# A change to a kernel

A Trainium2 kernel in raw Bass. Each change is traced through the code before it is run; then its result is given, and at the end why.

## The inputs

From the reference program:

~~~python
kernel_name = 'mk_early_fusion_d1_tok_img768_r4_755968'
~~~

The reference program's inputs, by name, type and shape:

~~~text
x: float32 [32, 64, 64, 3]
txt: float32 [32, 32, 192]
L0_tok_W: float32 [768, 192]
L0_tok_b: float32 [192]
L0_tok_pos_emb: float32 [16, 192]
L0_attn_Wq: float32 [192, 192]
L0_attn_bq: float32 [192]
L0_attn_Wk: float32 [192, 192]
L0_attn_bk: float32 [192]
L0_attn_Wv: float32 [192, 192]
L0_attn_bv: float32 [192]
L0_attn_Wo: float32 [192, 192]
L0_attn_bo: float32 [192]
L0_ffn_gate_w: float32 [8, 192]
L0_ffn_w13: float32 [8, 1024, 192]
L0_ffn_w2: float32 [8, 192, 512]
L0_ffn_norm_w: float32 [8, 192]
~~~

## The kernel

This version passes the check below. Parts that the changes do not touch are left out, as marked.

~~~python
from contextlib import ExitStack
import numpy as np
import concourse.bass as bass
from concourse import mybir
F32 = mybir.dt.float32
BF16 = mybir.dt.bfloat16
U32 = mybir.dt.uint32
ALU = mybir.AluOpType
ACT = mybir.ActivationFunctionType
AX = mybir.AxisListType
P = 128
B, IMG, PATCH, CH = 32, 64, 16, 3
NPATCH = (IMG // PATCH) ** 2
PDIM = PATCH * PATCH * CH
PK = PDIM // P
NTXT = 32
S = NPATCH + NTXT
D = 192
D0, D1 = P, D - P
HEADS, HD = 12, 16
HG = HEADS // 4
NT = B // 2
HALF = 64
N = B * S
E, H = 8, 512
MH = H // P
CAP = -(-5 * 2 * N // (4 * E))
CC, CR = 4, CAP // 4
ROW = D + E + 2
W_COL, ID_COL, RMS_COL = D, D + E, D + E + 1
SPP = E * CAP // P
FAR = 1.0e5
LN_EPS, RMS_EPS = 1e-5, 1e-6
assert CAP == 480 and N == 1536
def shape_constants():
    c = {}
    half = D // 2
# ... lines 38 to 45 left out
    for lo in (0, HALF):
# ... lines 47 to 51 left out
    c["mask"] = np.tile(mask, (1, HEADS))
    live = np.zeros(P, bool)
    live[:S] = live[HALF:HALF + S] = True
    experts = np.tile(np.arange(E, dtype=np.float32), (P, 1))
# ... lines 56 to 64 left out
    before = (np.arange(P)[:, None] < np.arange(P)[None, :]) & live[:, None]
# ... lines 66 to 73 left out
SMALL = SPARE0 + SPP
PEEL = 6
STEPS = {"B": 1, "C": 1, "R1": 3, "R2": 8}
def build(nc, patches, txt, posb, tokb, tokw, wqkv, wo, gate, w13, w2, normw,
          rope, mask, small, order, ident, out):
    slots = nc.dram_tensor("slots", (E * CAP, ROW), F32, kind="Internal").ap()
    fused = nc.dram_tensor("patch_tokens", (B * NPATCH, D), F32, kind="Internal").ap()
    with ExitStack() as ctx:
        def sb(name, shape, dt=F32):
            return ctx.enter_context(nc.sbuf_tensor(name, shape, dt))
        def sem(name):
            return ctx.enter_context(nc.semaphore(name))
        ident_sb = sb("ident_sb", [P, P])
# ... lines 87 to 90 left out
        order_sb = sb("order_sb", [P, 2 * P], BF16)
# ... lines 92 to 96 left out
        wqkv0_sb = sb("wqkv0_sb", [P, 3 * D])
        wqkv1_sb = sb("wqkv1_sb", [D1 + 1, 3 * D])
        wo0_sb = sb("wo0_sb", [P, D])
        wo1_sb = sb("wo1_sb", [D1 + 1, D])
# ... lines 101 to 108 left out
        xT0 = sb("xT0", [P, 2, 2, HALF])
        xT1 = sb("xT1", [D1 + 1, 2, 2, HALF])
        rc = sb("rc", [P, 2 * D])
        rs = sb("rs", [P, 2 * D])
        qk = sb("qk", [P, 2, HEADS, 32])
        qkT = sb("qkT", [P, 2, 2, HG, P])
        vbd = sb("vbd", [P, 2, 2, HEADS // 2, 2, HD + 1])
        sm = sb("sm", [P, HEADS * S])
        mx = sb("mx", [P, HEADS])
        pr = sb("pr", [P, HEADS, 64])
        pT = sb("pT", [P, 2, HEADS // 2, P])
        rden = sb("rden", [P, HEADS])
        att = sb("att", [P, D])
        oT0 = sb("oT0", [P, P])
        oT1 = sb("oT1", [D1 + 1, P])
# ... lines 124 to 127 left out
        x2 = sb("x2", [P, 2, D])
# ... lines 129 to 139 left out
        hots = sb("hots", [P, 2, E], BF16)
# ... lines 141 to 166 left out
        bank = [ctx.enter_context(nc.psum_tensor(f"bank{i}", [P, 512], F32)) for i in range(8)]
# ... lines 168 to 176 left out
        s_qkv = sem("qkv_product"); s_rope = sem("rope_parts"); s_qk = sem("qk_ready")
        s_v = sem("v_ready"); s_qkt = sem("qk_turned"); s_qkT = sem("qkT_ready")
        sA = sem("vector_step_A")
        s_sc = sem("scores"); s_sh = sem("scores_shifted"); s_exp = sem("exp_ready")
        s_pt = sem("probs_turned"); s_pT = sem("pT_ready"); sB = sem("vector_step_B")
        s_scread = sem("scores_read")
        s_pv = sem("values_product"); s_att = sem("attention_ready"); s_ot = sem("attention_turned")
        s_oT = sem("oT_ready"); s_proj = sem("projection"); s_var2 = sem("variance2_ready")
        s_rstd2 = sem("rstd2_ready"); s_x2 = sem("x2_ready"); sC = sem("vector_step_C")
        s_res = sem("residual_added"); s_st2 = sem("statistics2"); s_mv2 = sem("mean_variance2")
        s_x2t = sem("x2_turned"); s_x2T = sem("x2T_ready"); s_ssq = sem("square_sum")
        s_ms = sem("mean_square"); s_rms = sem("rms_ready"); s_gate = sem("logits")
        s_lg = sem("logits_copied"); s_top = sem("logits_sorted"); s_choice = sem("choice_ready")
        s_chosen = sem("chosen_ready"); s_diff = sem("logit_gap"); s_ratio = sem("ratio_ready")
        s_hots = sem("hots_ready"); s_pos = sem("positions"); s_slot = sem("slot_ready")
        s_disp = sem("dispatched"); sR1 = sem("vector_step_R1")
        sR2 = sem("vector_step_R2"); s_rowx = sem("row_x_ready")
        s_w = [sem("expert_weights_even"), sem("expert_weights_odd")]; s_nw = sem("norm_w_in")
        s_zs = [sem("slots_in_even"), sem("slots_in_odd")]
# ... lines 196 to 200 left out
        def pipeline(eng, iteration):
            def stages(i):
                return ([0 <= i - k < NT for k in range(5)]
                        + [i % 2 == 1 and 5 <= i <= NT + 3, i % 2 == 0 and 6 <= i <= NT + 4])
            for i in range(PEEL):
                iteration(i, i // 2, i, i % 4, *stages(i))
            with eng.Fori(PEEL // 4, NT // 4 - 1) as turn:
                for k in range(PEEL, PEEL + 4):
                    iteration(turn * 4 + (k - 4), turn * 2 + (k // 2 - 2), PEEL, k % 4, *stages(k))
            for i in range(NT - 2, NT + 5):
                iteration(i, i // 2, i, i % 4, *stages(i))
        @block.sync
        def _(sp):
# ... lines 214 to 217 left out
            sp.dma_start(tokb_sb[:, :], tokb).then_inc(s_posb, 16)
            sp.dma_start(ident_sb[:, :], ident).then_inc(s_const, 16)
            sp.wait_ge(s_gaps, 1)
            tx = txt.rearrange("(t two) s d -> two s t d", two=2)
            for two in range(2):
                at = two * HALF + NPATCH
                sp.dma_start(h_all[at:at + NTXT, :, :], tx[two]).then_inc(s_txt, 16)
            sp.dma_start(rope_sb[:, :, :], rope.rearrange("p (a b) -> p a b", a=2)).then_inc(s_const, 16)
            sp.dma_start(mask_sb[:, :, :], mask.rearrange("p (a b) -> p a b", a=HEADS)).then_inc(s_const, 16)
            sp.dma_start(small_sb[:, :], small).then_inc(s_const, 16)
            sp.dma_start(orderf_sb[:, :], order).then_inc(s_const, 16)
            sp.dma_start(wqkv0_sb[:, :], wqkv[0:P, :]).then_inc(s_wqkv, 16)
            sp.dma_start(wqkv1_sb[:, :], wqkv[P:D + 1, :]).then_inc(s_wqkv, 16)
            sp.dma_start(wo0_sb[:, :], wo[0:P, :]).then_inc(s_wo, 16)
            sp.dma_start(wo1_sb[:, :], wo[P:D + 1, :]).then_inc(s_wo, 16)
            sp.dma_start(gate_sb[:, 0, :], gate[0:P, :]).then_inc(s_wo, 16)
            sp.dma_start(gate_sb[0:D1, 1, :], gate[P:D, :]).then_inc(s_wo, 16)
            sp.wait_ge(s_ptok, 4)
            sp.dma_start(fused.rearrange("(g p) d -> p g d", p=P), ptok_sb[:, :, :]).then_inc(s_ptok_out, 16)
            sp.wait_ge(s_ptok_out, 16)
            fu = fused.rearrange("(t two s) d -> two s t d", two=2, s=NPATCH)
            for two in range(2):
                sp.dma_start(h_all[two * HALF:two * HALF + NPATCH, :, :], fu[two]).then_inc(s_ptok_in, 16)
            sp.wait_ge(s_zero, 1)
            sp.dma_start(slots.rearrange("(p r) c -> p r c", p=P), zero_sb[:, :, :]).then_inc(s_slots0, 16)
# ... lines 243 to 246 left out
            def load_weights(e, par):
                sp.dma_start(w13a_sb[:, par, :], w13[bass.ds(e * D, P), :]).then_inc(s_w[par], 16)
                sp.dma_start(w13b_sb[:, par, :], w13[bass.ds(e * D + P, D1), :]).then_inc(s_w[par], 16)
                sp.dma_start(w2_sb[:, par, :, :],
                             w2[bass.ds(e * H, H), :].rearrange("(m p) d -> p m d", p=P)).then_inc(s_w[par], 16)
            def load_slots(e, par):
                sp.dma_start(zs[:, par, :, :],
                             slots[bass.ds(e * CAP, CAP), :].rearrange("(c p) r -> p c r", p=CR)).then_inc(s_zs[par], 16)
            load_weights(0, 0)
            load_weights(1, 1)
            sp.wait_ge(s_x2, NT)
            ho = out[0:N, :].rearrange("(b s) d -> b s d", s=S).rearrange("(t two) s d -> two s t d", two=2)
            for two in range(2):
                sp.dma_start(ho[two], h_all[two * HALF:two * HALF + S, :, :]).then_inc(s_h_out, 16)
            sp.wait_ge(s_disp, 32 * NT)
            load_slots(0, 0)
            load_slots(1, 1)
            with sp.Fori(1, E // 2) as pair:
                for par in range(2):
                    e = pair * 2
                    sp.wait_ge(s_down, 2 * (e + (par - 1)))
                    load_weights(e + par, par)
                    sp.wait_ge(s_yw, CC * (e + (par - 1)))
                    sp.wait_ge(s_tok, e + (par - 1))
                    load_slots(e + par, par)
        @block.tensor
        def _(pe):
            pe.wait_ge(s_tokw, 16)
            pe.wait_ge(s_patch, 32)
            for g in range(4):
                for k in range(PK):
                    mm = pe.matmul(bank[g][:, 0:D], patch_sb[:, k, g * P:(g + 1) * P], tokw_sb[:, k, :],
                                   start=(k == 0), stop=(k == PK - 1))
                mm.then_inc(s_pe_tok, 1)
            pe.wait_ge(s_const, 16 * 5)
            pe.wait_ge(s_wqkv, 32)
            pe.wait_ge(s_wo, 64)
            pe.wait_ge(s_ones, 1)
            pe.wait_ge(s_ptok, 4)
            def iteration(i, half, i0, quad, a, b, c, d, m, r1, r2):
                par = quad % 2
                if a:
                    pe.wait_ge(s_xn, i + 1)
                    if i0 >= 1:
                        pe.wait_ge(s_rope, i)
                    pe.transpose(bank[4][:, 0:P], xn[:, 0:D0], ident_sb[:, :])
                    pe.transpose(bank[4][0:D1, P:2 * P], xn[:, D0:D], ident_sb[:, :]).then_inc(s_xt, 1)
                if b:
                    pe.wait_ge(s_qkT, 2 * i)
                    if i0 >= 2:
                        pe.wait_ge(s_pT, 2 * (i - 1))
                    q = 1 - par
                    for j in range(4):
                        for g in range(HG):
                            for lo in (0, HALF):
                                mm = pe.matmul(bank[j][lo:lo + HALF, g * S:(g + 1) * S],
                                               qkT[32 * j:32 * j + HD, q, 0, g, lo:lo + HALF],
                                               qkT[32 * j:32 * j + HD, q, 1, g, lo:lo + S],
                                               start=True, stop=True)
                    mm.then_inc(s_sc, 1)
                if a:
                    pe.wait_ge(s_xT, i + 1)
                    x0 = xT0[:, :, :, :].rearrange("p a b c -> p (a b c)")
                    x1 = xT1[:, :, :, :].rearrange("p a b c -> p (a b c)")
                    pe.matmul(bank[4][:, 0:2 * D], x0[:, HALF:3 * HALF], wqkv0_sb[:, 0:2 * D], start=True, stop=False)
                    pe.matmul(bank[4][:, 0:2 * D], x1[:, HALF:3 * HALF], wqkv1_sb[:, 0:2 * D], start=False, stop=True)
                    if i0 >= 1:
                        pe.wait_ge(s_v, 4 * i)
                    for two in range(2):
                        o = bank[5][:, two * D:(two + 1) * D]
                        pe.matmul(o, x0[:, two * P:(two + 1) * P], wqkv0_sb[:, 2 * D:3 * D], start=True, stop=False)
                        mm = pe.matmul(o, x1[:, two * P:(two + 1) * P], wqkv1_sb[:, 2 * D:3 * D], start=False, stop=True)
                    mm.then_inc(s_qkv, 1)
                if c:
                    pe.wait_ge(s_pT, 2 * (i - 1))
                    pe.wait_ge(s_v, 4 * (i - 1))
                    if i0 >= 3:
                        pe.wait_ge(s_res, i - 2)
                    for p in range(HEADS // 2):
                        for two in range(2):
                            lo = two * HALF
                            w = 2 * (HD + 1)
                            mm = pe.matmul(bank[6][lo:lo + HALF, p * w:(p + 1) * w],
                                           pT[:, par, p, lo:lo + HALF],
                                           vbd[:, par, two, p, :, :].rearrange("p a b -> p (a b)"),
                                           start=True, stop=True)
                    mm.then_inc(s_pv, 1)
                if b:
                    pe.wait_ge(s_exp, i)
                    for p in range(HEADS // 2):
                        mm = pe.transpose(bank[p // 3][:, (p % 3) * P:(p % 3 + 1) * P],
                                          pr[:, 2 * p:2 * p + 2, :].rearrange("p a b -> p (a b)"), ident_sb[:, :])
                        if p % 3 == 2:
                            mm.then_inc(s_pt, 1)
                if r1:
                    pe.wait_ge(s_hots, half - 1)
                    pe.wait_ge(s_lg, i - 3)
                    p0 = 2 * P
                    pe.matmul(bank[7][:, p0:p0 + E], order_sb[:, 0:P], hots[:, 0, :], start=True, stop=True)
                    pe.matmul(bank[7][:, p0 + E:p0 + 2 * E], order_sb[:, 0:P], hots[:, 1, :], start=True, stop=False)
                    pe.matmul(bank[7][:, p0 + E:p0 + 2 * E], order_sb[:, P:2 * P], hots[:, 0, :], start=False, stop=True)
                    pe.matmul(bank[7][:, p0 + 2 * E:p0 + 3 * E], order_sb[:, P:2 * P], hots[:, 0, :], start=True, stop=False)
                    pe.matmul(bank[7][:, p0 + 2 * E:p0 + 3 * E], order_sb[:, P:2 * P], hots[:, 1, :],
                              start=False, stop=True).then_inc(s_pos, 1)
                if d:
                    pe.wait_ge(s_x2, i - 2)
                    if i0 >= 4:
                        pe.wait_ge(s_lg, i - 3)
                    if i0 >= 6 and not par:
                        pe.wait_ge(sR2, STEPS["R2"] * (half - 3) + 2)
                    pe.transpose(bank[7][:, 0:P], x2[:, 1 - par, 0:D0], ident_sb[:, :])
                    pe.transpose(bank[7][0:D1, P:2 * P], x2[:, 1 - par, D0:D], ident_sb[:, :]).then_inc(s_x2t, 1)
                if c:
                    pe.wait_ge(s_att, i - 1)
                    pe.transpose(bank[6][:, 0:P], att[:, 0:D0], ident_sb[:, :])
                    pe.transpose(bank[6][0:D1, P:2 * P], att[:, D0:D], ident_sb[:, :]).then_inc(s_ot, 1)
                if a:
                    pe.wait_ge(s_qk, i + 1)
                    if b:
                        pe.wait_ge(s_scread, i)
                    for r in range(2):
                        for g in range(HG):
                            mm = pe.transpose(bank[2 + r][:, g * P:(g + 1) * P],
                                              qk[:, r, 4 * g:4 * g + 4, :].rearrange("p a b -> p (a b)"), ident_sb[:, :])
                        mm.then_inc(s_qkt, 1)
                if d:
                    pe.wait_ge(s_x2T, i - 2)
                    pe.matmul(bank[7][:, 0:E], x2T0[:, :], gate_sb[:, 0, :], start=True, stop=False)
                    pe.matmul(bank[7][:, 0:E], x2T1[:, :], gate_sb[0:D1, 1, :], start=False, stop=True).then_inc(s_gate, 1)
                if c:
                    pe.wait_ge(s_oT, i - 1)
                    pe.matmul(bank[6][:, 0:D], oT0[:, :], wo0_sb[:, :], start=True, stop=False)
                    pe.matmul(bank[6][:, 0:D], oT1[:, :], wo1_sb[:, :], start=False, stop=True).then_inc(s_proj, 1)
            pipeline(pe, iteration)
            def turn(e, par):
                pe.wait_ge(s_zn, CC * (e + 1))
                for c in range(CC):
                    pe.transpose(bank[4][:, c * CR:(c + 1) * CR], zn[:, c, 0:D0], ident_sb[0:CR, 0:CR])
                    mm = pe.transpose(bank[5][0:D1, c * CR:(c + 1) * CR], zn[:, c, D0:D], ident_sb[0:CR, 0:CR])
                mm.then_inc(s_zt, 1)
            def expert(e, e0, par, more):
                pe.wait_ge(s_w[par], 24 * (e - par) + 48)
                pe.wait_ge(s_z, 2 * (e + 1))
                for m in range(MH):
                    q = 2 * (m % 2)
                    if e0 >= 1 or m >= 2:
                        pe.wait_ge(s_hT, MH * e + m - 1)
                    for r in range(2):
                        cols = slice(r * H + m * P, r * H + (m + 1) * P)
                        pe.matmul(bank[q + r][:, 0:CAP], w13a_sb[:, par, cols], z0[:, par, :], start=True, stop=False)
                        mm = pe.matmul(bank[q + r][:, 0:CAP], w13b_sb[:, par, cols], z1[:, par, :], start=False, stop=True)
                    mm.then_inc(s_up, 1)
                if more:
                    turn(e + 1, 1 - par)
                pe.wait_ge(s_hT, MH * (e + 1))
                for c in range(CC):
                    if c % 2 == 0 and e0 >= 1:
                        pe.wait_ge(s_yx, 2 * e + (c // 2 - 1))
                    for m in range(MH):
                        mm = pe.matmul(bank[6 + c // 2][0:CR, (c % 2) * D:(c % 2 + 1) * D],
                                       hT[:, m, c * CR:(c + 1) * CR], w2_sb[:, par, m, :],
                                       start=(m == 0), stop=(m == MH - 1))
                    if c % 2 == 1:
                        mm.then_inc(s_down, 1)
            turn(0, 0)
            expert(0, 0, 0, True)
            expert(1, 1, 1, True)
            with pe.Fori(1, E // 2 - 1) as pair:
                expert(pair * 2, 2, 0, True)
                expert(pair * 2 + 1, 3, 1, True)
            expert(E - 2, E - 2, 0, True)
            expert(E - 1, E - 1, 1, False)
        @block.scalar
        def _(act):
            act.wait_ge(s_ones, 1)
            def iteration(i, half, i0, quad, a, b, c, d, m, r1, r2):
                par = quad % 2
                if a:
                    act.wait_ge(s_xt, i + 1)
                    if i0 >= 1:
                        act.wait_ge(s_qkv, i)
                    for n, xT, at in ((P, xT0, 0), (D1, xT1, P)):
                        turned = bank[4][0:n, at:at + P].rearrange("p (a c) -> p a c", a=2)
                        ins = act.copy(xT[0:n, :, :, :], turned.unsqueeze(2).to_broadcast([n, 2, 2, HALF]))
                    ins.then_inc(s_xT, 1)
                if d:
                    act.wait_ge(s_x2, i - 2)
                    if i0 >= 5:
                        act.wait_ge(s_ms, i - 4)
                    act.activation(squares[:, :], x2[:, 1 - par, :], ACT.Square, scale=D ** -0.5,
                                   accum_out=ssq[:, 1 - par:2 - par]).then_inc(s_ssq, 1)
                    if i0 >= 6:
                        act.wait_ge(s_disp, 32 * (i - 6))
                    act.copy(rows[:, (quad + 1) % 4, 0:D],
                             x2[:, 1 - par, :]).then_inc(s_rowx, 1)
                if r1:
                    act.wait_ge(s_diff, half - 1)
                    if i0 >= 6:
                        act.wait_ge(sR2, STEPS["R2"] * (half - 2))
                    act.activation(ratio[:, :], gapd[:, :], ACT.Exp).then_inc(s_ratio, 1)
                if b:
                    act.wait_ge(s_sh, i)
                    if i0 >= 2:
                        act.wait_ge(s_pt, 2 * (i - 1))
                    act.activation(pr[:, :, 0:S].rearrange("p (g j) k -> p j g k", j=4),
                                   sm[:, :].rearrange("p (j g k) -> p j g k", j=4, g=HG), ACT.Exp).then_inc(s_exp, 1)
                if a:
                    act.wait_ge(s_qkv, i + 1)
                    if i0 >= 2:
                        act.wait_ge(s_pv, i - 1)
                    for two in range(2):
                        for odd in range(2):
                            lo = odd * HALF
                            act.copy(vbd[lo:lo + HALF, par, two, :, odd, 0:HD],
                                     bank[5][lo:lo + HALF, two * D:(two + 1) * D].rearrange(
                                         "p (a b d) -> p a b d", b=2, d=HD)[:, :, odd, :]).then_inc(s_v, 1)
                if b:
                    for r in range(2):
                        act.wait_ge(s_pt, 2 * (i - 1) + r + 1)
                        if r == 0 and i0 >= 3:
                            act.wait_ge(s_pv, i - 2)
                        act.copy(pT[:, 1 - par, 3 * r:3 * r + 3, :].rearrange("p a b -> p (a b)"),
                                 bank[r][:, 0:3 * P]).then_inc(s_pT, 1)
                if d:
                    act.wait_ge(s_x2t, i - 2)
                    if i0 >= 4:
                        act.wait_ge(s_gate, i - 3)
                    act.copy(x2T0[:, :], bank[7][:, 0:P])
                    act.copy(x2T1[:, :], bank[7][0:D1, P:2 * P]).then_inc(s_x2T, 1)
                if c:
                    act.wait_ge(s_ot, i - 1)
                    if i0 >= 3:
                        act.wait_ge(s_proj, i - 2)
                    act.copy(oT0[:, :], bank[6][:, 0:P])
                    act.copy(oT1[0:D1, :], bank[6][0:D1, P:2 * P]).then_inc(s_oT, 1)
                if a:
                    for r in range(2):
                        act.wait_ge(s_qkt, 2 * i + r + 1)
                        if r == 0 and (i0 >= 2):
                            act.wait_ge(s_sc, i - 1)
# ... lines 487 to 489 left out
            def prepare(e, e0, par):
                act.wait_ge(s_zt, e + 1)
                if e0 >= 2:
                    act.wait_ge(s_up, MH * (e - 1))
                idx = e
                act.mul(z0[:, par, :], bank[4][:, 0:CAP], nw0_sb[:, bass.ds(idx, 1)]).then_inc(s_z, 1)
                act.mul(z1[:, par, :], bank[5][0:D1, 0:CAP], nw1_sb[:, bass.ds(idx, 1)]).then_inc(s_z, 1)
            def expert(e, e0, par, more):
                for m in range(MH):
# ... lines 499 to 519 left out
        def _(dve):
# ... lines 521 to 526 left out
            dve.memset(count[:, :], 0.0)
            dve.memset(vbd[:, :, :, :, :, :], 0.0).then_inc(s_pre, 1)
            dve.wait_ge(s_pre, 2)
            dve.memset(vbd[0:HALF, :, :, :, 0, HD:HD + 1], 1.0)
            dve.memset(vbd[HALF:P, :, :, :, 1, HD:HD + 1], 1.0).then_inc(s_ones, 1)
            dve.wait_ge(s_posb, 32)
            dve.tensor_tensor(posb_sb[:, :], posb_sb[:, :], tokb_sb[:, :], ALU.add).then_inc(s_posum, 1)
# ... lines 534 to 538 left out
            dve.tensor_copy(zero_sb[:, :, ID_COL], small_sb[:, SPARE0:SPARE0 + SPP]).then_inc(s_zero, 1)
            dve.tensor_copy(order_sb[:, :], orderf_sb[:, :]).then_inc(s_order, 1)
            dve.wait_ge(s_gaps, 1)
            dve.wait_ge(s_txt, 32)
# ... lines 543 to 553 left out
            def norm1(t, t0):
                if t0 >= 1:
                    dve.wait_ge(s_xt, t)
                dve.tensor_scalar(xn[:, :], h_all[:, bass.ds(t, 1), :].rearrange("p a d -> p (a d)"),
                                  mv[:, bass.ds(t, 1), 0], rstd1[:, bass.ds(t, 1)],
                                  ALU.subtract, ALU.mult).then_inc(s_xn, 1)
            def steps(sem_, name, t):
                k = [0]
                def link(ins, wait=True):
                    k[0] += 1
                    ins.then_inc(sem_, 1)
                    if wait:
                        dve.wait_ge(sem_, STEPS[name] * t + k[0])
                def done():
                    assert k[0] == STEPS[name], (name, k[0])
                return link, done
            norm1(0, 0)
            def iteration(i, half, i0, quad, a, b, c, d, m, r1, r2):
                par = quad % 2
                if d:
                    dve.wait_ge(s_rstd2, i - 2)
                    if i0 >= 5:
                        dve.wait_ge(s_rowx, i - 4)
                        dve.wait_ge(s_x2t, i - 4)
                    dve.tensor_scalar(x2[:, 1 - par, :], h_all[:, bass.ds(i - 3, 1), :].rearrange("p a d -> p (a d)"),
                                      mv2[:, 0:1], rstd2[:, :], ALU.subtract, ALU.mult).then_inc(s_x2, 1)
                if m:
                    q = par
                    dve.wait_ge(s_gate, i - 3)
                    dve.tensor_copy(lg[:, :], bank[7][:, 0:E]).then_inc(s_lg, 1)
                    dve.wait_ge(s_ones, 1)
                    dve.wait_ge(s_lg, i - 3)
                    dve.max(top[:, q, :], lg[:, :]).then_inc(s_top, 1)
                    dve.wait_ge(s_ones, 1)
# ... lines 588 to 593 left out
                if r1:
# ... lines 595 to 597 left out
                    link(dve.tensor_tensor(hot[:, :, :, :].rearrange("p a b e -> p (a b) e"), ex,
                                           chosen[:, :].unsqueeze(2).to_broadcast([P, 4, E]), ALU.is_equal))
                    dve.tensor_tensor(hots[:, :, :], hot[:, :, 0, :], hot[:, :, 1, :], ALU.add).then_inc(s_hots, 1)
                    link(dve.tensor_scalar(base[:, :], chosen[:, :], float(CAP), small_sb[:, GAP0:GAP0 + 1],
                                           ALU.mult, ALU.add), wait=False)
                    link(dve.tensor_copy(over[:, :], chosen[:, :]), wait=False)
                    done()
                if r2:
                    link, done = steps(sR2, "R2", half - 3)
                    dve.wait_ge(s_pos, half - 2)
                    p0 = 2 * P
                    link(dve.tensor_tensor(pos[:, :, :], bank[7][:, p0:p0 + 2 * E].rearrange("p (a e) -> p a e", a=2),
                                           count[:, :].unsqueeze(1).to_broadcast([P, 2, E]), ALU.add))
                    link(dve.tensor_tensor(count[:, :], bank[7][:, p0 + 2 * E:p0 + 3 * E], count[:, :], ALU.add), wait=False)
                    dve.tensor_tensor(posk[:, :, :, :], hot[:, :, :, :],
                                      pos[:, :, :].unsqueeze(2).to_broadcast([P, 2, 2, E]), ALU.mult)
                    dve.wait_ge(s_ratio, half - 2)
                    link(dve.tensor_scalar(total[:, :], ratio[:, :], 1.0, None, ALU.add))
                    link(dve.tensor_reduce(pk[:, :], posk[:, :, :, :].rearrange("p a b e -> p (a b) e"), AX.X, ALU.add),
                         wait=False)
                    link(dve.reciprocal(wts[:, :, 0], total[:, :]))
                    link(dve.tensor_tensor(base[:, :], base[:, :], pk[:, :], ALU.add), wait=False)
                    dve.tensor_tensor(wts[:, :, 1], wts[:, :, 0], ratio[:, :], ALU.mult)
                    link(dve.tensor_scalar(over[:, :], pk[:, :], float(CAP), FAR, ALU.is_ge, ALU.mult))
                    if i0 >= 6:
                        dve.wait_ge(s_disp, 64 * (half - 3))
                    dve.tensor_tensor(slot[:, :],
                                      over[:, :], base[:, :], ALU.add)
                    link(dve.tensor_tensor(wk[:, :, :, :], hot[:, :, :, :],
                                           wts[:, :, :].unsqueeze(3).to_broadcast([P, 2, 2, E]), ALU.mult))
                    dve.tensor_tensor(rows[:, (quad + 2) % 4:(quad + 2) % 4 + 2, W_COL:W_COL + E], wk[:, :, 0, :], wk[:, :, 1, :],
                                      ALU.add).then_inc(s_slot, 1)
                    done()
                if b:
                    link, done = steps(sB, "B", i - 1)
                    dve.wait_ge(s_sc, i)
                    if i0 >= 2:
                        dve.wait_ge(s_exp, i - 1)
                    for j in range(4):
                        ins = dve.tensor_tensor(sm[:, j * HG * S:(j + 1) * HG * S], bank[j][:, 0:HG * S],
                                                mask_sb[:, 0:HG, :].rearrange("p a b -> p (a b)"), ALU.add)
                        if j == 3:
                            ins.then_inc(s_scread, 1)
                    dve.wait_ge(s_scread, i)
                    sm3 = sm[:, :].rearrange("p (h k) -> p h k", k=S)
                    link(dve.tensor_reduce(mx[:, :], sm3, AX.X, ALU.max))
# ... lines 644 to 646 left out
                if a:
                    dve.wait_ge(s_qkv, i + 1)
                    if i0 >= 1:
                        dve.wait_ge(s_qk, i)
                    q2 = bank[4][:, 0:2 * D]
                    dve.tensor_tensor(rc[:, :], q2, rope_sb[:, 0, :], ALU.mult)
                    pairs = q2.rearrange("p (n two) -> p n two", two=2)
                    rs2 = rs[:, :].rearrange("p (n two) -> p n two", two=2)
                    sn2 = rope_sb[:, 1, :].rearrange("p (n two) -> p n two", two=2)
                    dve.tensor_tensor(rs2[:, :, 0], pairs[:, :, 1], sn2[:, :, 0], ALU.mult)
                    dve.tensor_tensor(rs2[:, :, 1], pairs[:, :, 0], sn2[:, :, 1], ALU.mult).then_inc(s_rope, 1)
                if c:
                    link, done = steps(sC, "C", i - 2)
                    dve.wait_ge(s_pv, i - 1)
                    o4 = bank[6][:, 0:HEADS * (HD + 1)].rearrange("p (h d) -> p h d", h=HEADS)
                    link(dve.reciprocal(rden[:, :], o4[:, :, HD]))
                    if i0 >= 3:
                        dve.wait_ge(s_ot, i - 2)
                    dve.tensor_tensor(att[:, :].rearrange("p (h d) -> p h d", h=HEADS), o4[:, :, 0:HD],
                                      rden[:, :].unsqueeze(2).to_broadcast([P, HEADS, HD]),
                                      ALU.mult).then_inc(s_att, 1)
                if a and i0 + 1 < NT:
                    norm1(i + 1, i0 + 1)
                if c:
                    dve.wait_ge(s_proj, i - 1)
                    ht = h_all[:, bass.ds(i - 2, 1), :].rearrange("p a d -> p (a d)")
                    dve.tensor_tensor(ht, bank[6][:, 0:D], ht, ALU.add).then_inc(s_res, 1)
                    dve.wait_ge(s_ones, 1)
                    dve.wait_ge(s_res, i - 1)
                    dve.bn_stats(st2[:, :], ht).then_inc(s_st2, 1)
                    dve.wait_ge(s_ones, 1)
# ... lines 678 to 685 left out
            def scale(e, e0, par):
                dve.wait_ge(s_zs[par], 8 * (e - par) + 16)
                if e0 >= 1:
                    dve.wait_ge(s_zt, e)
                if e0 >= 2:
                    dve.wait_ge(s_add, 64 * (e - 1))
                dve.tensor_copy(tok[:, par, :], zs[:, par, :, ID_COL]).then_inc(s_tok, 1)
                for c in range(CC):
                    dve.tensor_scalar(zn[:, c, :], zs[:, par, c, 0:D], zs[:, par, c, RMS_COL:RMS_COL + 1],
                                      None, ALU.mult).then_inc(s_zn, 1)
            def expert(e, e0, par, more):
                if more:
                    scale(e + 1, e0 + 1, 1 - par)
                for m in range(MH):
                    dve.wait_ge(s_silu, MH * e + m + 1)
                    if e0 >= 1 and m == 0:
                        dve.wait_ge(s_down, 2 * e)
                    dve.tensor_tensor(hT[:, m, :], sg[:, m % 2, :], bank[2 * (m % 2) + 1][:, 0:CAP],
                                      ALU.mult).then_inc(s_hT, 1)
                for r in range(2):
                    dve.wait_ge(s_down, 2 * e + r + 1)
                    if e0 >= 1 and r == 0:
                        dve.wait_ge(s_yw, CC * e)
                    dve.tensor_tensor(yx[:, 2 * r:2 * r + 2, :],
                                      bank[6 + r][0:CR, 0:2 * D].rearrange("p (a d) -> p a d", a=2),
                                      zs[:, par, 2 * r:2 * r + 2, 0:D], ALU.add).then_inc(s_yx, 1)
            scale(0, 0, 0)
            expert(0, 0, 0, True)
            expert(1, 1, 1, True)
            with dve.Fori(1, E // 2 - 1) as pair:
                expert(pair * 2, 2, 0, True)
                expert(pair * 2 + 1, 3, 1, True)
            expert(E - 2, E - 2, 0, True)
            expert(E - 1, E - 1, 1, False)
        @block.gpsimd
        def _(pool):
            pool.memset(h_all[32:64, :, :], 0.0)
            pool.memset(h_all[96:P, :, :], 0.0).then_inc(s_gaps, 1)
            pool.wait_ge(s_const, 16 * 5)
            pool.wait_ge(s_stat, 1)
            pool.tensor_tensor(rstd1[:, :], ve1[:, :], small_sb[:, POW0:POW0 + NT], ALU.pow).then_inc(s_rstd1, 1)
            pool.wait_ge(s_slots0, 16)
            def iteration(i, half, i0, quad, a, b, c, d, m, r1, r2):
                par = quad % 2
                if d:
                    q = 1 - par
                    pool.wait_ge(s_ssq, i - 2)
                    pool.tensor_tensor(ms[:, q:q + 1], ssq[:, q:q + 1], small_sb[:, EPS0:EPS0 + 1],
                                       ALU.add).then_inc(s_ms, 1)
                    pool.wait_ge(s_ms, i - 2)
                    if i0 >= 6:
                        pool.wait_ge(s_disp, 32 * (i - 6))
                        pool.wait_ge(s_ms, i - 2)
                    r = (quad + 1) % 4
                    pool.tensor_copy(rows[:, r, ID_COL:ID_COL + 1], small_sb[:, bass.ds(i + (IDS0 - 3), 1)])
                    pool.tensor_tensor(rows[:, r, RMS_COL:RMS_COL + 1], ms[:, q:q + 1],
                                       small_sb[:, POW0:POW0 + 1], ALU.pow).then_inc(s_rms, 1)
                if a:
                    pool.wait_ge(s_rope, i + 1)
                    if i0 >= 1:
                        pool.wait_ge(s_qkt, 2 * i)
                    pool.tensor_tensor(qk[:, :, :, 0:HD].rearrange("p a h d -> p (a h) d"),
                                       rc[:, :].rearrange("p (h d) -> p h d", d=HD),
                                       rs[:, :].rearrange("p (h d) -> p h d", d=HD), ALU.add).then_inc(s_qk, 1)
                for t, q in ([(i - 6, par)] if i0 >= 6 else []) + ([(i - 5, 1)] if i0 == NT + 4 else []):
                    pool.wait_ge(s_ones, 1)
                    pool.wait_ge(s_slot, half - 2)
                    pool.wait_ge(s_rms, t + 1)
                    pool.wait_ge(s_rowx, t + 1)
                    for k in range(2):
                        pool.indirect_dma_start(
                            out=slots, out_offset=bass.IndirectOffsetOnAxis(
                                ap=slot[:, 2 * q + k:2 * q + k + 1], axis=0),
                            in_=rows[:, (quad + 2 + (q - par)) % 4, :], in_offset=None,
                            bounds_check=E * CAP - 1, oob_is_err=False).then_inc(s_disp, 16)
                if c:
                    pool.wait_ge(s_var2, i - 1)
                    if i0 >= 3:
                        pool.wait_ge(s_x2, i - 2)
                    pool.tensor_tensor(rstd2[:, :], ve2[:, :], small_sb[:, POW0:POW0 + 1],
                                       ALU.pow).then_inc(s_rstd2, 1)
            pipeline(pool, iteration)
            pool.wait_ge(s_h_out, 48)
            for e in range(E):
                pool.wait_ge(s_tok, e + 1)
                if e >= 1:
                    pool.wait_ge(s_add, 64 * e)
                for c in range(CC):
                    pool.wait_ge(s_yw, CC * e + c + 1)
                    pool.indirect_dma_start(
                        out=out, out_offset=bass.IndirectOffsetOnAxis(ap=tok[:, e % 2, c:c + 1], axis=0),
                        in_=yw[:, c, :], in_offset=None,
                        bounds_check=N + CAP - 1, oob_is_err=True, compute_op=ALU.add).then_inc(s_add, 16)
            pool.wait_ge(s_add, 64 * E)
_INS = ["patches", "txt", "posb", "tokb", "tokw", "wqkv", "wo", "gate", "w13", "w2", "normw",
        "rope", "mask", "small", "order", "ident"]
def kernel(x, txt, L0_tok_W, L0_tok_b, L0_tok_pos_emb, L0_attn_Wq, L0_attn_bq, L0_attn_Wk, L0_attn_bk,
           L0_attn_Wv, L0_attn_bv, L0_attn_Wo, L0_attn_bo, L0_ffn_gate_w, L0_ffn_w13, L0_ffn_w2,
           L0_ffn_norm_w):
    import concourse.bacc as bacc
    from concourse.bass_utils import run_bass_kernel_spmd
    g = IMG // PATCH
    a = {k: np.asarray(v) for k, v in locals().copy().items() if isinstance(v, np.ndarray) or hasattr(v, "dtype")}
    flat = a["x"].reshape(B, g, PATCH, g, PATCH, CH).transpose(2, 4, 5, 0, 1, 3).reshape(PK, P, B * NPATCH)
    arrays = {
        "patches": flat.transpose(1, 0, 2),
        "txt": a["txt"],
        "posb": np.tile(a["L0_tok_pos_emb"], (P // NPATCH, 1)),
        "tokb": np.tile(a["L0_tok_b"][None, :], (P, 1)),
        "tokw": a["L0_tok_W"].reshape(PK, P, D).transpose(1, 0, 2),
        "wqkv": np.concatenate([
            np.concatenate([a["L0_attn_Wq"], a["L0_attn_Wk"], a["L0_attn_Wv"]], axis=1),
# ... lines 798 to 804 left out
    }
    nc = bacc.Bacc("TRN2", target_bir_lowering=False, num_devices=1)
    feeds, args = {}, []
    for name in _INS:
        arr = np.ascontiguousarray(arrays[name])
        feeds[f"in_{name}"] = arr
        args.append(nc.dram_tensor(f"in_{name}", arr.shape, mybir.dt.from_np(arr.dtype), kind="ExternalInput").ap())
    args.append(nc.dram_tensor("out_rows", (N + CAP, D), F32, kind="ExternalOutput").ap())
# ... lines 813 to 816 left out
~~~

## The check

Each version is built for the chip and then run in the instruction-level simulator with its race detector on. The run must end, and the outputs must be finite and agree with the reference within bounds. A version can fail by a data race, a semaphore race, a deadlock, NaN or inf, wrong values, a read of memory that it has not written, or a refusal by the build. The simulator fills memory that was never written with NaN and refuses most reads of bytes that still belong to an earlier tile.

## Change 1, to the kernel above

~~~diff
--- before.py
+++ after.py
@@ -291,6 +291,45 @@
                         pe.wait_ge(s_rope, i)
                     pe.transpose(bank[4][:, 0:P], xn[:, 0:D0], ident_sb[:, :])
                     pe.transpose(bank[4][0:D1, P:2 * P], xn[:, D0:D], ident_sb[:, :]).then_inc(s_xt, 1)
+                if c:
+                    pe.wait_ge(s_pT, 2 * (i - 1))
+                    pe.wait_ge(s_v, 4 * (i - 1))
+                    if i0 >= 3:
+                        pe.wait_ge(s_res, i - 2)
+                    for p in range(HEADS // 2):
+                        for two in range(2):
+                            lo = two * HALF
+                            w = 2 * (HD + 1)
+                            mm = pe.matmul(bank[6][lo:lo + HALF, p * w:(p + 1) * w],
+                                           pT[:, par, p, lo:lo + HALF],
+                                           vbd[:, par, two, p, :, :].rearrange("p a b -> p (a b)"),
+                                           start=True, stop=True)
+                    mm.then_inc(s_pv, 1)
+                if a:
+                    pe.wait_ge(s_xT, i + 1)
+                    x0 = xT0[:, :, :, :].rearrange("p a b c -> p (a b c)")
+                    x1 = xT1[:, :, :, :].rearrange("p a b c -> p (a b c)")
+                    pe.matmul(bank[4][:, 0:2 * D], x0[:, HALF:3 * HALF], wqkv0_sb[:, 0:2 * D], start=True, stop=False)
+                    pe.matmul(bank[4][:, 0:2 * D], x1[:, HALF:3 * HALF], wqkv1_sb[:, 0:2 * D], start=False, stop=True)
+                    if i0 >= 1:
+                        pe.wait_ge(s_v, 4 * i)
+                    for two in range(2):
+                        o = bank[5][:, two * D:(two + 1) * D]
+                        pe.matmul(o, x0[:, two * P:(two + 1) * P], wqkv0_sb[:, 2 * D:3 * D], start=True, stop=False)
+                        mm = pe.matmul(o, x1[:, two * P:(two + 1) * P], wqkv1_sb[:, 2 * D:3 * D], start=False, stop=True)
+                    mm.then_inc(s_qkv, 1)
+                if d:
+                    pe.wait_ge(s_x2, i - 2)
+                    if i0 >= 4:
+                        pe.wait_ge(s_lg, i - 3)
+                    if i0 >= 6 and not par:
+                        pe.wait_ge(sR2, STEPS["R2"] * (half - 3) + 2)
+                    pe.transpose(bank[7][:, 0:P], x2[:, 1 - par, 0:D0], ident_sb[:, :])
+                    pe.transpose(bank[7][0:D1, P:2 * P], x2[:, 1 - par, D0:D], ident_sb[:, :]).then_inc(s_x2t, 1)
+                if c:
+                    pe.wait_ge(s_att, i - 1)
+                    pe.transpose(bank[6][:, 0:P], att[:, 0:D0], ident_sb[:, :])
+                    pe.transpose(bank[6][0:D1, P:2 * P], att[:, D0:D], ident_sb[:, :]).then_inc(s_ot, 1)
                 if b:
                     pe.wait_ge(s_qkT, 2 * i)
                     if i0 >= 2:
@@ -305,42 +344,24 @@
                                                start=True, stop=True)
                     mm.then_inc(s_sc, 1)
                 if a:
-                    pe.wait_ge(s_xT, i + 1)
-                    x0 = xT0[:, :, :, :].rearrange("p a b c -> p (a b c)")
-                    x1 = xT1[:, :, :, :].rearrange("p a b c -> p (a b c)")
-                    pe.matmul(bank[4][:, 0:2 * D], x0[:, HALF:3 * HALF], wqkv0_sb[:, 0:2 * D], start=True, stop=False)
-                    pe.matmul(bank[4][:, 0:2 * D], x1[:, HALF:3 * HALF], wqkv1_sb[:, 0:2 * D], start=False, stop=True)
-                    if i0 >= 1:
-                        pe.wait_ge(s_v, 4 * i)
-                    for two in range(2):
-                        o = bank[5][:, two * D:(two + 1) * D]
-                        pe.matmul(o, x0[:, two * P:(two + 1) * P], wqkv0_sb[:, 2 * D:3 * D], start=True, stop=False)
-                        mm = pe.matmul(o, x1[:, two * P:(two + 1) * P], wqkv1_sb[:, 2 * D:3 * D], start=False, stop=True)
-                    mm.then_inc(s_qkv, 1)
+                    pe.wait_ge(s_qk, i + 1)
+                    if b:
+                        pe.wait_ge(s_scread, i)
+                    for r in range(2):
+                        for g in range(HG):
+                            mm = pe.transpose(bank[2 + r][:, g * P:(g + 1) * P],
+                                              qk[:, r, 4 * g:4 * g + 4, :].rearrange("p a b -> p (a b)"), ident_sb[:, :])
+                        mm.then_inc(s_qkt, 1)
                 if c:
-                    pe.wait_ge(s_pT, 2 * (i - 1))
-                    pe.wait_ge(s_v, 4 * (i - 1))
-                    if i0 >= 3:
-                        pe.wait_ge(s_res, i - 2)
-                    for p in range(HEADS // 2):
-                        for two in range(2):
-                            lo = two * HALF
-                            w = 2 * (HD + 1)
-                            mm = pe.matmul(bank[6][lo:lo + HALF, p * w:(p + 1) * w],
-                                           pT[:, par, p, lo:lo + HALF],
-                                           vbd[:, par, two, p, :, :].rearrange("p a b -> p (a b)"),
-                                           start=True, stop=True)
-                    mm.then_inc(s_pv, 1)
-                if b:
-                    pe.wait_ge(s_exp, i)
-                    for p in range(HEADS // 2):
-                        mm = pe.transpose(bank[p // 3][:, (p % 3) * P:(p % 3 + 1) * P],
-                                          pr[:, 2 * p:2 * p + 2, :].rearrange("p a b -> p (a b)"), ident_sb[:, :])
-                        if p % 3 == 2:
-                            mm.then_inc(s_pt, 1)
+                    pe.wait_ge(s_oT, i - 1)
+                    pe.matmul(bank[6][:, 0:D], oT0[:, :], wo0_sb[:, :], start=True, stop=False)
+                    pe.matmul(bank[6][:, 0:D], oT1[:, :], wo1_sb[:, :], start=False, stop=True).then_inc(s_proj, 1)
+                if d:
+                    pe.wait_ge(s_x2T, i - 2)
+                elif r1:
+                    pe.wait_ge(s_lg, i - 3)
                 if r1:
                     pe.wait_ge(s_hots, half - 1)
-                    pe.wait_ge(s_lg, i - 3)
                     p0 = 2 * P
                     pe.matmul(bank[7][:, p0:p0 + E], order_sb[:, 0:P], hots[:, 0, :], start=True, stop=True)
                     pe.matmul(bank[7][:, p0 + E:p0 + 2 * E], order_sb[:, 0:P], hots[:, 1, :], start=True, stop=False)
@@ -349,34 +370,15 @@
                     pe.matmul(bank[7][:, p0 + 2 * E:p0 + 3 * E], order_sb[:, P:2 * P], hots[:, 1, :],
                               start=False, stop=True).then_inc(s_pos, 1)
                 if d:
-                    pe.wait_ge(s_x2, i - 2)
-                    if i0 >= 4:
-                        pe.wait_ge(s_lg, i - 3)
-                    if i0 >= 6 and not par:
-                        pe.wait_ge(sR2, STEPS["R2"] * (half - 3) + 2)
-                    pe.transpose(bank[7][:, 0:P], x2[:, 1 - par, 0:D0], ident_sb[:, :])
-                    pe.transpose(bank[7][0:D1, P:2 * P], x2[:, 1 - par, D0:D], ident_sb[:, :]).then_inc(s_x2t, 1)
-                if c:
-                    pe.wait_ge(s_att, i - 1)
-                    pe.transpose(bank[6][:, 0:P], att[:, 0:D0], ident_sb[:, :])
-                    pe.transpose(bank[6][0:D1, P:2 * P], att[:, D0:D], ident_sb[:, :]).then_inc(s_ot, 1)
-                if a:
-                    pe.wait_ge(s_qk, i + 1)
-                    if b:
-                        pe.wait_ge(s_scread, i)
-                    for r in range(2):
-                        for g in range(HG):
-                            mm = pe.transpose(bank[2 + r][:, g * P:(g + 1) * P],
-                                              qk[:, r, 4 * g:4 * g + 4, :].rearrange("p a b -> p (a b)"), ident_sb[:, :])
-                        mm.then_inc(s_qkt, 1)
-                if d:
-                    pe.wait_ge(s_x2T, i - 2)
                     pe.matmul(bank[7][:, 0:E], x2T0[:, :], gate_sb[:, 0, :], start=True, stop=False)
                     pe.matmul(bank[7][:, 0:E], x2T1[:, :], gate_sb[0:D1, 1, :], start=False, stop=True).then_inc(s_gate, 1)
-                if c:
-                    pe.wait_ge(s_oT, i - 1)
-                    pe.matmul(bank[6][:, 0:D], oT0[:, :], wo0_sb[:, :], start=True, stop=False)
-                    pe.matmul(bank[6][:, 0:D], oT1[:, :], wo1_sb[:, :], start=False, stop=True).then_inc(s_proj, 1)
+                if b:
+                    pe.wait_ge(s_exp, i)
+                    for p in range(HEADS // 2):
+                        mm = pe.transpose(bank[p // 3][:, (p % 3) * P:(p % 3 + 1) * P],
+                                          pr[:, 2 * p:2 * p + 2, :].rearrange("p a b -> p (a b)"), ident_sb[:, :])
+                        if p % 3 == 2:
+                            mm.then_inc(s_pt, 1)
             pipeline(pe, iteration)
             def turn(e, par):
                 pe.wait_ge(s_zn, CC * (e + 1))
@@ -748,8 +750,8 @@
                                        rc[:, :].rearrange("p (h d) -> p h d", d=HD),
                                        rs[:, :].rearrange("p (h d) -> p h d", d=HD), ALU.add).then_inc(s_qk, 1)
                 for t, q in ([(i - 6, par)] if i0 >= 6 else []) + ([(i - 5, 1)] if i0 == NT + 4 else []):
+                    pool.wait_ge(s_slot, half - 2)
                     pool.wait_ge(s_ones, 1)
-                    pool.wait_ge(s_slot, half - 2)
                     pool.wait_ge(s_rms, t + 1)
                     pool.wait_ge(s_rowx, t + 1)
                     for k in range(2):
~~~

### Trace

1. The hunks, in diff order.
 - Hunk 1 (PE) places four blocks right after the `xn` transposes: `c` PV (bank 6, `s_pT`, `s_v`, `s_res`, `s_pv`); `a` QKV (banks 4 and 5, `s_xT`, `s_v`, `s_qkv`); `d` x2 transposes (bank 7, `s_x2`, `s_lg`, `sR2`, `s_x2t`); `c` att transposes (bank 6, `s_att`, `s_ot`). Scores (`b`, banks 0-3, `s_sc`) follow.
 - Hunk 2 (PE) puts the qk transposes (banks 2-3, `s_qk`, `s_scread`, `s_qkt`) and the projection (bank 6, `s_oT`, `s_proj`) after scores, then a `s_x2T` or `s_lg` wait before the `r1` matmuls in bank 7.
 - Hunk 3 (PE) leaves the gate matmuls after `r1` and moves the probability transposes (banks 0-1, `s_exp`, `s_pt`) to the end.
 - Hunk 4 (Pool) swaps the `s_ones` and `s_slot` waits.

2. Stage flags: `stages(i)` gives `a` from i=0, `b` from i=1, `c` from i=2, `d` from i=3, `m` from i=4. No operand changed shape or memory, so legality is unchanged.

3. Trip i=0, PE: `s_xn >= 1`, transposes, `s_xT >= 1`, QKV, `s_qkv`=1, then `s_qk >= 1` and the qk transposes. ACT copies V (`s_v`=4) and, by the wait `s_qkt`, qkT; the increment of `s_qkT` is in left-out lines, but scores wait for `2 * i`. DVE computes rope and Pool raises `s_qk`. Nothing here depends on a moved block.

4. Trip i=1, PE: does QKV before scores stall? It needs `s_xT >= 2` and `s_v >= 4`. ACT's `s_xT` copy is its first block in the trip, and `s_v`=4 dates from trip 0. Scores then need `s_qkT >= 2`, from trip 0, and give `s_sc`=1. DVE adds the mask, raises `s_scread` to 1, then does rope. The qk transposes wait `s_qk >= 2` and `s_scread >= 1`, so banks 2-3 have been read. The probability transposes wait `s_exp >= 1`; exp follows `s_sh`, which follows the reads of banks 0-1. The trip finishes with `s_pt`=2, and ACT gives `s_pT`=2.

5. Trip i=2, PE, up to att. `xn` transposes need `s_xn >= 3` (norm1(2) in DVE trip 1) and `s_rope >= 2`: met. PV needs `s_pT >= 2` and `s_v >= 4`: both met; it reads `pT[:, 0]` and `vbd[:, 0]`, written in trips 1 and 0, and gives `s_pv`=1. QKV needs `s_xT >= 3` and `s_v >= 8`: met by ACT's first block and by its trip 1. `s_qkv`=3. `d` is false.

6. Trip i=2, PE, next: `pe.wait_ge(s_att, i - 1)`, so `s_att >= 1`. Who raises it first? Only the DVE `c` block, `ALU.mult).then_inc(s_att, 1)`, whose first trip is i=2. What stands before it on DVE in that trip? The `b` block comes first, with `dve.wait_ge(s_sc, i)`, so `s_sc >= 2`. The only `s_sc` increment is `mm.then_inc(s_sc, 1)` in the PE `b` block. Trip 1 gave 1; the second belongs to trip 2, now placed after the att wait. PE therefore holds at `s_att >= 1` while DVE holds at `s_sc >= 2`, and neither reaches the increment the other needs.

7. Could another engine break the circle? ACT in trip 2 holds at `act.wait_ge(s_sh, i)`, which needs DVE's shifted scores for the second tile. Pool in trip 2 holds at `s_rope >= 3`, behind DVE's `b` block. SP holds at `s_x2 >= NT` at the latest. None raises `s_att` or `s_sc`. A middle trip, i=8, has the same shape: PE wants `s_att >= 7` before giving `s_sc`=8, DVE wants `s_sc >= 8` before giving `s_att`=7. Only the last trips, with `b` false, are free of it.

8. Remaining places. The `r1` matmuls now follow `s_x2T >= i - 2`, and that ACT copy follows x2 transposes that waited `s_lg >= i - 3`; where `d` is false the `elif r1` restores the `s_lg` wait. The bank 7 ordering is thus kept. Pool's swap of two plain waits changes nothing about what both together require. Bank 6 runs PV, att read, att transposes, oT copy, projection, guarded by `s_att` and `s_oT`.

9. Weighing: no race appears in trips 0 and 1 or in the part of trip 2 that executes. The cycle between PE and DVE in trip 2 is reached on every schedule and is made of printed lines alone; the left-out lines of `iteration` cannot move the printed DVE `b` block behind `c`. The forecast is a hang.

Verdict before the run: it deadlocks (chance of passing: 2 in 100).

### Result

The version deadlocked.

~~~text
DeadlockException: Deadlock detected!
simulate(): machine quiescent with 9 timeline(s) still parked — deadlock:
  Core 0: DVE waits for PE, PE waits for DVE.
  The program has branches, so an instruction said to be still to come may never run.
  Core 0: DVE is stuck at I-2484 (EventSemaphore, just before kernel.py:639): scores (Sem131) is 1 and must be >= 2. PE I-332 (Matmult, kernel.py:341) would add 1, but comes 26 instructions after I-305, where PE is stuck; 10 more instructions would add to it.
  Core 0: PE is stuck at I-305 (Matmult, kernel.py:331): attention_ready (Sem139) is 0 and must be >= 1. DVE I-2501 (TensorTensor, kernel.py:667) would add 1, but comes 12 instructions after I-2484, where DVE is stuck; 11 more instructions would add to it.
  Core 0: PL is stuck at I-3530 (EventSemaphore, just before kernel.py:749): rope_parts (Sem125) is 2 and must be >= 3. DVE I-2497 (TensorTensor, kernel.py:659) would add 1, but comes 10 instructions after I-2484, where DVE is stuck; 9 more instructions would add to it.
  Core 0: SP is stuck at I-88 (DMACopy, kernel.py:260): x2_ready (Sem145) is 0 and must be >= 16. DVE I-2515 (TensorScalarPtr, kernel.py:580) would add 1, but comes 20 instructions after I-2484, where DVE is stuck; 11 more instructions would add to it.
  Core 0: ACT is stuck at I-1660 (EventSemaphore, just before kernel.py:453): scores_shifted (Sem132) is 1 and must be >= 2. DVE I-2492 (TensorTensor, kernel.py:646) would add 1, but comes 6 instructions after I-2484, where DVE is stuck;
~~~

## Trying a fix

Step 6 found it: DVE at I-2484 has scores 1 of 2, PE at I-305 has attention_ready 0 of 1. The same slip recurs: PE wants `s_oT` before raising `s_pt`, while ACT wants `s_pt` before its `oT0` copy. Both orders need mending.

~~~diff
--- before.py
+++ after.py
@@ -327,8 +327,4 @@
                     pe.transpose(bank[7][:, 0:P], x2[:, 1 - par, 0:D0], ident_sb[:, :])
                     pe.transpose(bank[7][0:D1, P:2 * P], x2[:, 1 - par, D0:D], ident_sb[:, :]).then_inc(s_x2t, 1)
-                if c:
-                    pe.wait_ge(s_att, i - 1)
-                    pe.transpose(bank[6][:, 0:P], att[:, 0:D0], ident_sb[:, :])
-                    pe.transpose(bank[6][0:D1, P:2 * P], att[:, D0:D], ident_sb[:, :]).then_inc(s_ot, 1)
                 if b:
                     pe.wait_ge(s_qkT, 2 * i)
@@ -344,4 +340,8 @@
                                                start=True, stop=True)
                     mm.then_inc(s_sc, 1)
+                if c:
+                    pe.wait_ge(s_att, i - 1)
+                    pe.transpose(bank[6][:, 0:P], att[:, 0:D0], ident_sb[:, :])
+                    pe.transpose(bank[6][0:D1, P:2 * P], att[:, D0:D], ident_sb[:, :]).then_inc(s_ot, 1)
                 if a:
                     pe.wait_ge(s_qk, i + 1)
@@ -353,4 +353,11 @@
                                               qk[:, r, 4 * g:4 * g + 4, :].rearrange("p a b -> p (a b)"), ident_sb[:, :])
                         mm.then_inc(s_qkt, 1)
+                if b:
+                    pe.wait_ge(s_exp, i)
+                    for p in range(HEADS // 2):
+                        mm = pe.transpose(bank[p // 3][:, (p % 3) * P:(p % 3 + 1) * P],
+                                          pr[:, 2 * p:2 * p + 2, :].rearrange("p a b -> p (a b)"), ident_sb[:, :])
+                        if p % 3 == 2:
+                            mm.then_inc(s_pt, 1)
                 if c:
                     pe.wait_ge(s_oT, i - 1)
@@ -373,11 +380,4 @@
                     pe.matmul(bank[7][:, 0:E], x2T0[:, :], gate_sb[:, 0, :], start=True, stop=False)
                     pe.matmul(bank[7][:, 0:E], x2T1[:, :], gate_sb[0:D1, 1, :], start=False, stop=True).then_inc(s_gate, 1)
-                if b:
-                    pe.wait_ge(s_exp, i)
-                    for p in range(HEADS // 2):
-                        mm = pe.transpose(bank[p // 3][:, (p % 3) * P:(p % 3 + 1) * P],
-                                          pr[:, 2 * p:2 * p + 2, :].rearrange("p a b -> p (a b)"), ident_sb[:, :])
-                        if p % 3 == 2:
-                            mm.then_inc(s_pt, 1)
             pipeline(pe, iteration)
             def turn(e, par):
~~~

Scores now precede the `s_att` wait, so DVE can reach its `c` block. The probability transposes precede the projection, so ACT can copy `pT`, `x2T0` and `oT0` in its own order. No count changes. Banks 0 and 1 stay guarded by `s_exp` and `s_pT`, bank 6 by `s_att`, `s_oT` and `s_res`. The remaining risk is a wait in a left-out line or a bank 7 ordering; the printed waits cover the latter. Chance of passing: 90 in 100.

The patched version passed the check.

The run confirms that the two moves together end the hang; neither was tested alone, so the `s_oT` and `s_pt` cycle rests on the code, and the patched version was not run on a chip. The patch cures the fault. PV, QKV and the x2 transposes keep their new places ahead of scores; the att and probability transposes lose theirs. For the second cycle, moving ACT's `pT` copies behind its `oT0` copy is another place, not run.

## Why change 1 failed

The deciding rule comes from code and message: each engine meets its waits in its own program order, so a wait placed ahead of an increment that the wait's producer needs before it raises that count can never be met. Before the change, PE gave scores ahead of the att wait and the probability transposes ahead of the `s_oT` wait.

A chip would be harmed too: the Trainium skill's page on debugging hangs lists an unsatisfiable set of semaphore waits as a cause of hangs.

The trace in hindsight. The trace's forecast of a hang was right, by the true cause; step 6 decided it, and step 7's positions of ACT and Pool match the message as well.

Step 7 is false in "Only the last trips, with `b` false, are free of it": trips 0 and 1 are free too, since `c` starts at i=2.

Step 8 checked banks 6 and 7 but missed the second cycle through `s_oT` and `s_pt` and, from trip 3, a like one through `s_x2T` and `s_pt`, since ACT copies `pT` before `x2T0`. The patched version has neither.

Step 3 rested on left-out lines for the `s_qkT` increment. The first run settles this for trip 0: `scores` is 1, so the wait of trip 1 for `s_qkT >= 2` was met. Step 3 is false in "Nothing here depends on a moved block": step 1 lists QKV and the qk transposes as moved; it is the order of the `a` blocks within trip 0 that stays the same.

To carry over. When blocks of a software pipeline are reordered on one engine, compare each wait that now stands ahead of other increments, whether the wait or the increment moved, with the block order of the engine that raises it. Follow that engine's own waits through other engines, and check that no increment this engine must supply first now lies after the wait. Continue past the first cycle, here to `s_oT` against `s_pt`.
